# A change to a kernel

A Trainium2 kernel in raw Bass. Each change is traced through the code before it is run; then its result is given, and at the end why.

## The inputs

From the reference program:

~~~python
kernel_name = 'mk_xattn_ffn_d1_seqx_r8_f4d3d4'
~~~

The reference program's inputs, by name, type and shape:

~~~text
x: float32 [64, 64, 256]
ctx_512: float32 [64, 64, 64]
L0_xattn_Wq: float32 [2048, 256]
L0_xattn_w_kc_q: float32 [16, 128, 192]
L0_xattn_w_kc_kv: float32 [16, 128, 64]
L0_xattn_W_qr: float32 [16, 192, 64]
L0_xattn_W_kr: float32 [16, 64, 64]
L0_xattn_Wo: float32 [256, 2048]
L0_ffn_w1: float32 [1024, 256]
L0_ffn_w2: float32 [256, 1024]
~~~

## The kernel

This version passes the check below. Parts that the changes do not touch are left out, as marked.

~~~python
from contextlib import ExitStack
import numpy as np
import concourse.bass as bass
from concourse import mybir
F32 = mybir.dt.float32
F32R = mybir.dt.float32r
BF16 = mybir.dt.bfloat16
I32 = mybir.dt.int32
ALU = mybir.AluOpType
ACT = mybir.ActivationFunctionType
AX = mybir.AxisListType
P = 128
B, S, D = 64, 64, 256
L, DC = 64, 64
H, K = 16, 128
DCQ, R = 192, 64
F = 1024
HP = H // 2
KC = D // P
FC = F // P
NT = B * S // P
BB = 4
NB = B // BB
TB = BB * S
SLOTS = HP * 2
MAGIC = 1.5 * 2.0 ** 23
EPS_LN = 1e-5
EPS_Q = 1e-5
EPS_N = 1e-12
GT = 4
NG = NT // GT
GR = 4
GB = 4
QR = 8
QC = 16
CUBIC = 8.0 / 3.0
RSQRT_SCALE = -0.5 / CUBIC ** 3
RSQRT_OPS = 9
RSTD_STEPS = RSQRT_OPS + 3
KR = 8
YR = 4
GB = 4
LAST = NT + 7
NORM_STEPS = RSQRT_OPS + 4
def build(nc, x, kv, wq, wk_t, wqr, wkr_t, wkv, wo_t, w1_t, w2_t, consts, out):
    with ExitStack() as ctx:
        place = [(nc.sbuf_base + 63) // 64 * 64]
        def sb(name, shape, dt, at=None):
            size = int(np.prod(shape[1:])) * (2 if dt == BF16 else 4)
            where = place[0] if at is None else at[0]
            assert where + size <= nc.sbuf_top, name
            t = nc.alloc_sbuf_tensor_at(name, list(shape), dt, offset=where)
            (place if at is None else at)[0] = where + (size + 63) // 64 * 64
            return t
        xs = sb("xs", [P, NT, D], F32)
        ah = sb("ah", [P, KC, H * DC], F32R)
        al = sb("al", [P, KC, H * DC], F32R)
        bh = sb("bh", [P, HP, D], F32R)
        bl = sb("bl", [P, HP, D], F32R)
        em = sb("em", [P, 2, P], F32R)
        ident = sb("ident", [P, P], F32)
        ones = sb("ones", [P, P], F32)
        w1q = sb("w1q", [P, KC, F], BF16)
        w2q = sb("w2q", [P, FC, D], BF16)
        st6 = sb("st6", [P, 4, 6], F32)
        mv = sb("mv", [P, NT, 2], F32)
        rstd = sb("rstd", [P, NT], F32)
        nmean = sb("nmean", [P, NT], F32)
        xsum = sb("xsum", [P, NT], F32)
        c1 = sb("c1", [P, NT], F32)
        nw = [sb(f"nw{i}", [P, NT], F32) for i in range(4)]
        c2 = sb("c2", [P, NT], F32)
        stat, amax, scl = [sb(n, [P, NB + 1, 4], F32) for n in ("stat", "amax", "scl")]
        wfactor = sb("wfactor", [P, 4], F32)
        rw = [sb(f"rw{i}", [P, 4], F32) for i in range(2)]
        warm = sb("warm", [P, NB], F32)
        wabs = sb("wabs", [P, 2], F32)
        wmean = sb("wmean", [P, 2], F32)
        wscale = sb("wscale", [P, 2], F32)
        base = place[0]
        at = [base]
        kvn = sb("kvn", [P, NT + 1, DC], F32, at)
        kvs = sb("kvs", [P, NT, DC], F32, at)
        kvt = sb("kvt", [P, KR, P], F32, at)
        xh = sb("xh", [P, 2, KC, TB], F32R, at)
        xl = sb("xl", [P, 2, KC, TB], F32R, at)
        xn = sb("xn", [P, 2, D], F32, at)
        shift = sb("shift", [P, 2, 512], F32R, at)
        red = sb("red", [P, 2, P], F32, at)
        free = at[0]
        at = [free]
        qf = sb("qf", [P, 2, HP, TB], F32, at)
        pe32 = sb("pe32", [P, 2, 2, 512], F32, at)
        late = at[0]
        ch = sb("ch", [P, 2, HP, P], F32R, at)
        cl = sb("cl", [P, 2, HP, P], F32R, at)
        cr = sb("cr", [P, HP, P], F32, at)
        rb = sb("rb", [P, 2, 512], F32, at)
        yc = sb("yc", [P, YR, D], F32, at)
        sqj = sb("sqj", [P, F], BF16, at)
        sqx = sb("sqx", [P, D], BF16, at)
        sqs = sb("sqs", [P, 2, D], BF16, at)
        nmax = sb("nmax", [32, 2, 64], F32R, at)
        rs = sb("rs", [P, 2, 64], F32, at)
        ri = sb("ri", [P, 2, 64], F32, at)
        xa = sb("xa", [P, D], F32, at)
        xq = sb("xq", [P, 2, D], BF16, at)
        xqt = sb("xqt", [P, 2, KC, P], BF16, at)
        yo = sb("yo", [P, 2, D], F32, at)
        ffn = at[0]
        g = sb("g", [P, GB, F], F32, at)
        tq = sb("tq", [P, F], F32, at)
        qb = sb("qb", [P, 2, F], BF16, at)
        qt = sb("qt", [P, 2, FC, P], BF16, at)
        wo_s = sb("wo_s", [P, H, D], F32, [late])
        at = [ffn]
        wkv_s = sb("wkv_s", [P, H, DC], F32, at)
        w1_s = sb("w1_s", [P, KC, F], F32, at)
        w2_s = sb("w2_s", [P, FC, D], F32, at)
        wabs_s = sb("wabs_s", [P, F * KC], F32, at)
        wq_s = sb("wq_s", [P, H, D], F32, [free])
        at_s = sb("at_s", [P, HP, D], F32, [free + 4 * H * D])
        at = [late]
        wk_a = sb("wk_a", [P, H, K], F32, at)
        wk_b = sb("wk_b", [P, HP, K], F32, at)
        wqr_b = sb("wqr_b", [P, HP, R], F32, at)
        at = [late + 4 * H * D]
        wkr_s = sb("wkr_s", [P, H, DC], F32, at)
        t_s = sb("t_s", [P, HP, K], F32, at)
        d_s = sb("d_s", [P, 2, HP, DC], F32, at)
        cst = sb("cst", [P, 2 * DC + 3 * P], F32, at)
        assert at[0] <= ffn
        at = [ffn]
        wqr_a = sb("wqr_a", [P, H, R], F32, at)
        kv_s = sb("kv_s", [P, B // 2, DC], F32, at)
        rot = sb("rot", [P, B // 2, DC], F32, at)
        ps = [ctx.enter_context(nc.psum_tensor(f"ps{i}", [P, 512], F32)) for i in range(4)]
        hps = [ctx.enter_context(nc.psum_tensor(f"hps{i}", [P, 1024], F32)) for i in range(2)]
        bank = [ps[0][:, :], ps[1][:, :], ps[2][:, :], ps[3][:, :],
                hps[0][:, 0:512], hps[0][:, 512:1024], hps[1][:, 0:512], hps[1][:, 512:1024]]
        QB, CB, SB, T, O = bank[0:2], bank[2:4], bank[4:6], bank[6], bank[7]
        fw = [T[:, 3 * P + 4 * i:3 * P + 4 * i + 4] for i in range(3)]
        gm = [T[:, 3 * P + 16 + 2 * i:3 * P + 18 + 2 * i] for i in range(2)]
        rinv_d = nc.dram_tensor("rinv_d", [2, 2, 2, 512], F32, kind="Internal").ap()
        names = []
        names += """qr_loaded qr_last_loaded k_loaded k_last_loaded kr_loaded wq_loaded0 wq_loaded1 kv_loaded consts_loaded x_loaded0 x_loaded1
            x_loaded2 x_loaded3 wkv_loaded w1_loaded w2_loaded wo_loaded kv_swapped shift_rows0 shift_rows1 rinv_stored0 rinv_stored1
            rinv_spread xqt_turned0 xqt_turned1 gqt_turned0 gqt_turned1 out_stored0 out_stored1""".split()
        names += """const_set shift_zeroed t_made t_copied d_made d_copied at_made at_copied a_made a_hi a_lo_done rope_steps rope_done kvt_made
            kvt_copied_first bn_stats bn_means x_sums rstd_steps""".split()
        names += """b_made b_hi_done b_lo_done w_abs_sums w_totals w_mean_steps w_scaled w_clipped w_ternary""".split()
        names += """x_normed xt_made xt_hi xt_lo queries q_copied scores quad_maxima red_turned row_maxima shifted exp_done
            quad_sums rinv_steps contexts ctx_divided ctx_hi ctx_lo projected residuals x_centred x_squared x_maxima""".split()
        names += """x_scale_steps x_scaled x_rounded hidden gelu_done g_squared g_maxima
            g_scale_steps norm_steps g_scaled g_rounded products outputs kvt_turned kvt_copied""".split()
        sem = {n: ctx.enter_context(nc.semaphore(n)) for n in names}
        def at_least(e, s, value):
            if value > 0:
                e.wait_ge(s, value)
        def rsqrt(e, v, y, a, t, out, done, n):
            def step(ins, wait=True):
                nonlocal n
                n = n + 1
                ins.then_inc(done, 1)
                if wait:
                    e.wait_ge(done, n)
            step(e.tensor_scalar(y.bitcast(I32), v.bitcast(I32), -0.5, float(0x5F3759DF), ALU.mult, ALU.add))
            step(e.scalar_tensor_tensor(out=t, in0=v, scalar=1.0, in1=y, op0=ALU.mult, op1=ALU.mult))
            step(e.scalar_tensor_tensor(out=a, in0=t, scalar=1.0, in1=y, op0=ALU.mult, op1=ALU.mult), False)
            step(e.scalar_tensor_tensor(out=t, in0=t, scalar=1.0, in1=y, op0=ALU.mult, op1=ALU.mult))
            step(e.scalar_tensor_tensor(out=t, in0=t, scalar=-10.0 / 3.0, in1=a, op0=ALU.add, op1=ALU.mult))
            step(e.scalar_tensor_tensor(out=y, in0=t, scalar=5.0, in1=y, op0=ALU.add, op1=ALU.mult))
            step(e.scalar_tensor_tensor(out=t, in0=v, scalar=1.0, in1=y, op0=ALU.mult, op1=ALU.mult))
            step(e.scalar_tensor_tensor(out=t, in0=t, scalar=1.0, in1=y, op0=ALU.mult, op1=ALU.mult))
            step(e.scalar_tensor_tensor(out=out, in0=t, scalar=-3.0 * CUBIC * CUBIC, in1=y, op0=ALU.add, op1=ALU.mult))
            return n
        XPARTS = [0, 4, 16, 24, NT]
        XLOADS = [0, 4, 16, 24, NT]
        def statistics(dve, first, last):
            for t in range(first, last + 1):
                if t < last:
                    if t >= 4:
                        dve.wait_ge(sem["bn_means"], t - 3)
                    if t in XLOADS[:4]:
                        dve.wait_ge(sem[f"x_loaded{XLOADS.index(t)}"], 16)
                    dve.bn_stats(st6[:, t % 4, :], xs[:, t, :]).then_inc(sem["bn_stats"], 1)
                if t > first:
                    dve.wait_ge(sem["bn_stats"], t)
                    dve.bn_aggr(mv[:, t - 1, :], st6[:, (t - 1) % 4, :]).then_inc(sem["bn_means"], 1)
        def reciprocal_deviations(dve, part):
            c = slice(XPARTS[part], XPARTS[part + 1])
            n = part * RSTD_STEPS + 1
            if part < 2:
                dve.wait_ge(sem["bn_means"], XPARTS[part + 1])
                dve.tensor_scalar(nw[0][:, c], mv[:, c, 1], EPS_LN, None, ALU.add).then_inc(sem["rstd_steps"], 1)
            else:
                dve.wait_ge(sem["x_sums"], 2 * (XPARTS[part + 1] - XPARTS[2]))
                dve.tensor_scalar(nw[0][:, c], mv[:, c, 1], 1.0 / D, EPS_LN, ALU.mult, ALU.add).then_inc(sem["rstd_steps"], 1)
            dve.wait_ge(sem["rstd_steps"], n)
            n = rsqrt(dve, nw[0][:, c], nw[1][:, c], nw[2][:, c], nw[3][:, c], nw[1][:, c], sem["rstd_steps"], n)
            dve.tensor_scalar(rstd[:, c], nw[1][:, c], RSQRT_SCALE, None, ALU.mult).then_inc(sem["rstd_steps"], 1)
            dve.wait_ge(sem["rstd_steps"], n + 1)
            dve.scalar_tensor_tensor(out=nmean[:, c], in0=mv[:, c, 0], scalar=-1.0 if part < 2 else 1.0, in1=rstd[:, c], op0=ALU.mult, op1=ALU.mult).then_inc(sem["rstd_steps"], 1)
        cos_t = cst[:, 0:DC]
        em_c = cst[:, 2 * DC:2 * DC + 2 * P]
        id_c = cst[:, 2 * DC + 2 * P:]
        hd = DC // 2
        def wide(t):
            return t.unsqueeze(1).to_broadcast([P, B // 2, t.shape[-1]])
        LEAST1 = EPS_N ** 2 * EPS_LN * D
        LEAST2 = EPS_N ** 2 / F
        FLOOR1 = EPS_Q * EPS_N * EPS_LN ** 0.5 / D ** 0.5 * D
        FLOOR2 = EPS_Q * EPS_N / F ** 0.5
        def tile(t):
            return 0 <= t < NT
        def turns(n):
            return range(4 * ((n + 2) // 4), 4 * ((n + 2) // 4) + 4) if n % 4 == 2 and n + 2 < NT else ()
        FOLD = [CB[0], CB[1], O, O]
        USES = [("x", 0), ("q", 0, 0), ("q", 0, 1), ("x", 1), ("q", 0, 2), ("q", 0, 3)]
        for n in range(LAST):
            k, b = n // 2 + 1, 2 * (n % 2)
            if n % 2 == 0 and tile(n - 5):
                USES += [("h", n - 5, 0), ("h", n - 5, 1)]
            if k < NB:
                USES.append(("q", k, b))
            if n % 2 and k + 1 < NB:
                USES.append(("x", k + 1))
            if k < NB:
                USES.append(("q", k, b + 1))
            if turns(n):
                USES.append(("k", (n + 2) // 4))
            if n % 2 and tile(n - 5):
                USES += [("h", n - 5, 0), ("h", n - 5, 1)]
        def hscale(a, t):
            return a[:, t // 2, t % 2:t % 2 + 1]
        def gscale(a, t):
            return a[:, t // 2 + 1, 2 + t % 2:3 + t % 2]
        def turn_bank(*use):
            return QB[USES.index(use) % 2]
        def free_bank(pe, *use):
            n = USES.index(use)
            if n >= 2:
                kind, a, *b = USES[n - 2]
                if kind == "q":
                    pe.wait_ge(sem["q_copied"], 4 * a + b[0] + 1)
                if kind == "x":
                    pe.wait_ge(sem["xt_lo"], a + 1)
                if kind == "h":
                    pe.wait_ge(sem["gelu_done"], 2 * a + b[0] + 1)
                if kind == "k":
                    pe.wait_ge(sem["kvt_copied"], a)
        DB = [bank[4], bank[5], bank[0], bank[1]]
        AT = [bank[2], bank[3], bank[6], bank[7]]
        AB = [bank[4], bank[5], bank[2], bank[3]]
        def norm_x(pool, t):
            at_least(pool, sem["xt_made"], t // 2)
            if t in XPARTS[1:4]:
                pool.wait_ge(sem["rstd_steps"], (XPARTS.index(t) + 1) * RSTD_STEPS)
            pool.tensor_scalar(xn[:, t % 2, :], xs[:, t, :], rstd[:, t:t + 1], nmean[:, t:t + 1], ALU.mult, ALU.add).then_inc(sem["x_normed"], 1)
        def x_hi(act, k):
            act.wait_ge(sem["xt_made"], k + 1)
            at_least(act, sem["queries"], 4 * (k - 1))
            act.activation(xh[:, k % 2, :, :], turn_bank("x", k).rearrange("p (c t) -> p c t", t=TB), ACT.Copy).then_inc(sem["xt_hi"], 1)
        def x_t(pe, k):
            pe.wait_ge(sem["x_normed"], 2 * k + 2)
            free_bank(pe, "x", k)
            for c in range(KC):
                for t in range(2):
                    m = pe.transpose(turn_bank("x", k)[:, c * TB + t * P:c * TB + (t + 1) * P], xn[:, t, c * P:(c + 1) * P], ident[:, :])
            m.then_inc(sem["xt_made"], 1)
        def x_lo(dve, k):
            dve.wait_ge(sem["xt_hi"], k + 1)
            dve.tensor_tensor(xl[:, k % 2, :, :].rearrange("p c t -> p (c t)"), turn_bank("x", k),
                              xh[:, k % 2, :, :].bitcast(F32).rearrange("p c t -> p (c t)"), ALU.subtract).then_inc(sem["xt_lo"], 1)
        with nc.Block() as block:
            @block.sync
            def _(sp):
                def shift_rows(u):
                    p = u % 2
                    sp.wait_ge(sem["row_maxima"], u + 1)
                    at_least(sp, sem["shifted"], 2 * (u - 1))
                    for gg in range(2):
                        sp.dma_start(shift[BB * gg:BB * gg + 2, p, :].bitcast(F32).rearrange("b (k s) -> b k s", s=32),
                                     nmax[:, p, 32 * gg:32 * gg + 32].bitcast(F32)).then_inc(sem[f"shift_rows{p}"], 16)
                def rinv_rows(u):
                    p = u % 2
                    sp.wait_ge(sem["rinv_steps"], 2 * u + 2)
                    at_least(sp, sem["rinv_spread"], 32 * (u - 1))
                    for b in range(2):
                        sp.dma_start(rinv_d[p, b, :, :].rearrange("g (k s) -> k g s", s=32),
                                     ri[64 + 16 * b:64 + 16 * b + 16, p, :].rearrange("k (g s) -> k g s", s=32)).then_inc(sem[f"rinv_stored{p}"], 16)
                def rinv_spread(u):
                    p = u % 2
                    sp.wait_ge(sem[f"rinv_stored{p}"], 32 * (u // 2 + 1))
                    at_least(sp, sem["ctx_divided"], 2 * u)
                    for half in range(2):
                        rows = rinv_d[p, :, :, :].rearrange("b g n -> (b g) n")[half:4 - half:3 - 2 * half, :]
                        sp.dma_start(rb[64 * half:64 * half + 64, :, :], rows.partition_broadcast(64)).then_inc(sem["rinv_spread"], 16)
                def turn_x(t):
                    sp.wait_ge(sem["x_rounded"], t + 1)
                    at_least(sp, sem["hidden"], 2 * (t - 1))
                    sp.dma_start_transpose(xqt[:, t % 2, :, :], xq[:, t % 2, :]).then_inc(sem[f"xqt_turned{t % 2}"], 16)
                def turn_g(t):
                    sp.wait_ge(sem["g_rounded"], t + 1)
                    at_least(sp, sem["products"], t - 1)
                    sp.dma_start_transpose(qt[:, t % 2, :, :], qb[:, t % 2, :]).then_inc(sem[f"gqt_turned{t % 2}"], 16)
                def store(t):
                    sp.wait_ge(sem["outputs"], t + 1)
                    sp.dma_start(out[:, t, :], yo[:, t % 2, :]).then_inc(sem[f"out_stored{t % 2}"], 16)
                sp.dma_start(wqr_a[:, :, :], wqr[0:P, :, :]).then_inc(sem["qr_loaded"], 16)
                sp.dma_start(wqr_b[0:R, :, :], wqr[P:DCQ, 0:HP, :]).then_inc(sem["qr_last_loaded"], 16)
                sp.dma_start(wk_b[0:R, :, :], wk_t[P:DCQ, 0:HP, :]).then_inc(sem["k_last_loaded"], 16)
                sp.dma_start(xs[:, 0:XLOADS[1], :], x[:, 0:XLOADS[1], :]).then_inc(sem["x_loaded0"], 16)
                sp.dma_start(wkr_s[0:R, :, :], wkr_t).then_inc(sem["kr_loaded"], 16)
                sp.dma_start(cst[:, 0:2 * DC + 2 * P], consts[:, 0:2 * DC + 2 * P]).then_inc(sem["consts_loaded"], 16)
                sp.dma_start(kv_s[:, :, :], kv).then_inc(sem["kv_loaded"], 16)
                sp.dma_start(id_c, consts[:, 2 * DC + 2 * BB * P:]).then_inc(sem["consts_loaded"], 16)
                sp.dma_start(wq_s[:, HP:H, :], wq[:, HP:H, :]).then_inc(sem["wq_loaded1"], 16)
                sp.dma_start(xs[:, XLOADS[1]:XLOADS[2], :], x[:, XLOADS[1]:XLOADS[2], :]).then_inc(sem["x_loaded1"], 16)
                sp.wait_ge(sem["t_made"], 1)
                sp.dma_start(wkv_s[:, :, :], wkv).then_inc(sem["wkv_loaded"], 16)
                sp.dma_start(wo_s[:, :, :], wo_t).then_inc(sem["wo_loaded"], 16)
                sp.wait_ge(sem["rope_done"], 1)
                sp.dma_start(kvs[0:DC, :, :], kvn[DC:P, 0:NT, :]).then_inc(sem["kv_swapped"], 16)
                sp.dma_start(kvs[DC:P, :, :], kvn[0:DC, 0:NT, :]).then_inc(sem["kv_swapped"], 16)
                sp.dma_start(xs[:, XLOADS[2]:XLOADS[3], :], x[:, XLOADS[2]:XLOADS[3], :]).then_inc(sem["x_loaded2"], 16)
                sp.dma_start(w1_s[:, :, :], w1_t.rearrange("(a p) n -> p a n", p=P)).then_inc(sem["w1_loaded"], 16)
                for n in range(LAST + 1):
                    if tile(n - 7):
                        turn_g(n - 7)
                    if tile(n):
                        shift_rows(n)
                    if tile(n - 1):
                        rinv_rows(n - 1)
                    if n % 2 and tile(n - 5):
                        turn_x(n - 5)
                        turn_x(n - 4)
                    if tile(n - 1):
                        rinv_spread(n - 1)
                    if n == 1:
                        sp.dma_start(w2_s[:, :, :], w2_t.rearrange("(a p) n -> p a n", p=P)).then_inc(sem["w2_loaded"], 16)
                    if n == 2:
                        sp.dma_start(xs[:, XLOADS[3]:XLOADS[4], :], x[:, XLOADS[3]:XLOADS[4], :]).then_inc(sem["x_loaded3"], 16)
                    if tile(n - 8):
                        store(n - 8)
                sp.wait_ge(sem["out_stored0"], 16 * (NT // 2))
                sp.wait_ge(sem["out_stored1"], 16 * (NT // 2))
            @block.gpsimd
            def _(pool):
                def ctx_lo(u, b):
                    pool.wait_ge(sem["ctx_hi"], 2 * u + b + 1)
                    at_least(pool, sem["projected"], u - 1)
                    pool.tensor_tensor(cl[:, u % 2, :, b * S:(b + 1) * S], cr[:, :, b * S:(b + 1) * S],
                                       ch[:, u % 2, :, b * S:(b + 1) * S].bitcast(F32), ALU.subtract).then_inc(sem["ctx_lo"], 1)
                def centre(t):
                    pool.wait_ge(sem["residuals"], t + 1)
                    at_least(pool, sem["x_squared"], t - YR + 1)
                    at_least(pool, sem["x_maxima"], t - YR + 1)
                    at_least(pool, sem["x_scaled"], t - YR + 1)
                    pool.tensor_scalar(yc[:, t % YR, :], xs[:, t, :], -float(D), xsum[:, t:t + 1], ALU.mult, ALU.add).then_inc(sem["x_centred"], 1)
                def x_round(t):
                    pool.wait_ge(sem["x_scale_steps"], 2 * (t // 2 + 1))
                    at_least(pool, sem["x_rounded"], t)
                    pool.tensor_scalar(xa[:, :], yc[:, t % YR, :], c1[:, t:t + 1], MAGIC, ALU.mult, ALU.add).then_inc(sem["x_scaled"], 1)
                    pool.wait_ge(sem["x_scaled"], t + 1)
                    at_least(pool, sem[f"xqt_turned{t % 2}"], 16 * (t // 2))
                    pool.tensor_scalar(xq[:, t % 2, :], xa[:, :], 1.0, -MAGIC, ALU.mult, ALU.add).then_inc(sem["x_rounded"], 1)
                def g_round(t):
                    if t == 0:
                        pool.wait_ge(sem["w_ternary"], 2)
                    pool.wait_ge(sem["g_scale_steps"], 2 * (t // 2 + 1))
                    at_least(pool, sem["g_rounded"], t)
                    pool.tensor_scalar(tq[:, :], g[:, t % GB, :], c2[:, t:t + 1], MAGIC, ALU.mult, ALU.add).then_inc(sem["g_scaled"], 1)
                    pool.wait_ge(sem["g_scaled"], t + 1)
                    at_least(pool, sem[f"gqt_turned{t % 2}"], 16 * (t // 2))
                    pool.tensor_scalar(qb[:, t % 2, :], tq[:, :], 1.0, -MAGIC, ALU.mult, ALU.add).then_inc(sem["g_rounded"], 1)
                def clip_weights(k):
                    pool.wait_ge(sem["w_mean_steps"], 4)
                    w = (w1_s, w2_s)[k]
                    pool.tensor_scalar(w[:, :, :], w[:, :, :], wscale[:, k:k + 1], MAGIC, ALU.mult, ALU.add).then_inc(sem["w_scaled"], 1)
                    pool.wait_ge(sem["w_scaled"], k + 1)
                    pool.tensor_scalar(w[:, :, :], w[:, :, :], MAGIC + 1.0, MAGIC - 1.0, ALU.min, ALU.max).then_inc(sem["w_clipped"], 1)
                pool.memset(ones[:, :], 1.0).then_inc(sem["const_set"], 1)
                pool.memset(shift[:, :, :].bitcast(F32), 0.0).then_inc(sem["shift_zeroed"], 1)
                pool.memset(red[:, :, :], 1.0).then_inc(sem["const_set"], 2)
                pool.wait_ge(sem["rstd_steps"], RSTD_STEPS)
                for t in range(2):
                    norm_x(pool, t)
# ... lines 389 to 407 left out
            def _(act):
                def q_out(k, b):
                    act.wait_ge(sem["queries"], 4 * k + b + 1)
                    at_least(act, sem["scores"], 2 * (k - 1))
                    act.activation(qf[:, k % 2, 2 * b:2 * b + 2, :], turn_bank("q", k, b).rearrange("p (h t) -> p h t", t=TB), ACT.Copy).then_inc(sem["q_copied"], 1)
                def kvt_out(m):
                    act.wait_ge(sem["kvt_turned"], m)
                    at_least(act, sem["scores"], 4 * m - 3)
                    act.activation(kvt[:, 4 * m % KR:4 * m % KR + 4, :], turn_bank("k", m).rearrange("p (i c) -> p i c", c=P), ACT.Copy).then_inc(sem["kvt_copied"], 1)
                def exp(u, b):
                    act.wait_ge(sem["shifted"], 2 * u + b + 1)
                    at_least(act, sem["contexts"], u - 1)
                    at_least(act, sem["quad_sums"], 2 * u + b - 3)
                    act.activation(pe32[:, u % 2, b, :], SB[b], ACT.Exp).then_inc(sem["exp_done"], 1)
                def ctx_hi(u, b):
                    act.wait_ge(sem["ctx_divided"], 2 * u + b + 1)
                    at_least(act, sem["projected"], u - 1)
                    act.activation(ch[:, u % 2, :, b * S:(b + 1) * S], cr[:, :, b * S:(b + 1) * S], ACT.Copy).then_inc(sem["ctx_hi"], 1)
                def square_x(t):
                    act.wait_ge(sem["x_centred"], t + 1)
                    at_least(act, sem["x_squared"], t)
                    act.activation(sqx[:, :], yc[:, t % YR, :], ACT.Square, scale=float(D) ** -0.5, accum_out=hscale(stat, t)).then_inc(sem["x_squared"], 1)
                def gelu(t, half):
                    act.wait_ge(sem["hidden"], 2 * t + half + 1)
                    if t in (1, 3) and half == 0:
                        act.wait_ge(sem["w_ternary"], (t + 1) // 2)
                    if half == 0:
                        act.wait_ge(sem["norm_steps"], NORM_STEPS * (t // 2 + 1))
                        at_least(act, sem["g_scaled"], t - GB + 1)
                        at_least(act, sem["g_maxima"], t - GB + 1)
                        at_least(act, sem["g_squared"], t - GB + 1)
                    act.activation(g[:, t % GB, 512 * half:512 * half + 512], turn_bank("h", t, half), ACT.Gelu, scale=hscale(scl, t)).then_inc(sem["gelu_done"], 1)
                def square_g(t):
                    act.wait_ge(sem["gelu_done"], 2 * t + 2)
                    at_least(act, sem["g_squared"], t)
                    act.activation(sqj[:, :], g[:, t % GB, :], ACT.Square, scale=float(F) ** -0.5, accum_out=gscale(stat, t)).then_inc(sem["g_squared"], 1)
                def w_sum(k):
                    w, s = ((w1_s, "w1_loaded"), (w2_s, "w2_loaded"))[k]
                    act.wait_ge(sem[s], 16)
                    at_least(act, sem["w_abs_sums"], k)
                    act.activation(wabs_s[:, :], w[:, :, :].rearrange("p a n -> p (a n)"), ACT.Abs,
                                   accum_out=wabs[:, k:k + 1]).then_inc(sem["w_abs_sums"], 1)
                def ternary(k):
                    act.wait_ge(sem["w_clipped"], k + 1)
                    w, q = ((w1_s, w1q), (w2_s, w2q))[k]
                    act.activation(q[:, :, :].rearrange("p a n -> p (a n)"), w[:, :, :].rearrange("p a n -> p (a n)"), ACT.Copy, bias=-MAGIC).then_inc(sem["w_ternary"], 1)
                def sums(first, last):
                    for t in range(first, last):
                        if t in XLOADS[2:4]:
                            act.wait_ge(sem[f"x_loaded{XLOADS.index(t)}"], 16)
                        at_least(act, sem["x_sums"], 2 * (t - XPARTS[2]) - 2)
                        act.activation(sqs[:, t % 2, :], xs[:, t, :], ACT.Copy, scale=-1.0 / D, accum_out=mv[:, t, 0:1]).then_inc(sem["x_sums"], 1)
                        act.wait_ge(sem["x_sums"], 2 * (t - XPARTS[2]) + 1)
                        act.activation(sqs[:, t % 2, :], xs[:, t, :], ACT.Square, bias=mv[:, t, 0:1], accum_out=mv[:, t, 1:2]).then_inc(sem["x_sums"], 1)
                def b_hi(q):
                    act.wait_ge(sem["b_made"], q + 1)
                    act.activation(bh[:, 2 * q:2 * q + 2, :], FOLD[q].rearrange("p (h d) -> p h d", d=D), ACT.Copy).then_inc(sem["b_hi_done"], 1)
# ... lines 465 to 476 left out
                                       ACT.Copy).then_inc(sem["d_copied"], 1)
# ... lines 478 to 538 left out
            def _(pe):
                def kv_t(m):
                    free_bank(pe, "k", m)
                    for i in range(4):
                        ins = pe.transpose(turn_bank("k", m)[:, i * P:(i + 1) * P], kvn[:, 4 * m + i:4 * m + i + 2, :].rearrange("p j d -> p (j d)"), ident[:, :])
                    ins.then_inc(sem["kvt_turned"], 1)
# ... lines 545 to 586 left out
                def shifts(u):
                    if u == 0:
                        pe.wait_ge(sem["shift_zeroed"], 1)
                    pe.wait_ge(sem[f"shift_rows{u % 2}"], 32 * (u // 2 + 1))
                    for b in range(2):
                        pe.matmul(SB[b], em[:, b, :], shift[:, u % 2, :], start=False, stop=True, skip_group_check=True).then_inc(sem["shifted"], 1)
                def contexts(u):
                    pe.wait_ge(sem["exp_done"], 2 * u + 2)
                    at_least(pe, sem["ctx_divided"], 2 * u)
                    for b in range(2):
                        for gg in range(2):
                            src, dst = slice(64 * (gg ^ b), 64 * (gg ^ b) + 64), slice(64 * gg, 64 * gg + 64)
                            m = pe.matmul(CB[b][dst, :], (kvn, kvs)[gg][src, u, :], pe32[src, u % 2, b, :], start=True, stop=True, skip_group_check=True)
                    m.then_inc(sem["contexts"], 1)
                def project(u, half):
                    if half == 0:
                        pe.wait_ge(sem["ctx_lo"], 2 * u + 2)
                        at_least(pe, sem["outputs"], u - 4)
                        at_least(pe, sem["residuals"], u)
                    for hp in range(half * HP // 2, (half + 1) * HP // 2):
                        c_h, c_l = ch[:, u % 2, hp, :], cl[:, u % 2, hp, :]
                        pe.matmul(O[:, 0:D], c_h, bh[:, hp, :], start=(hp == 0), stop=False)
                        pe.matmul(O[:, 0:D], c_h, bl[:, hp, :], start=False, stop=False)
                        m = pe.matmul(O[:, 0:D], c_l, bh[:, hp, :], start=False, stop=(hp == HP - 1))
                    if half == 1:
                        m.then_inc(sem["projected"], 1)
                def fold_out(q):
                    if q == 3:
                        pe.wait_ge(sem["b_lo_done"], 3)
                    for j in range(2):
                        for gg in range(2):
                            h = 2 * (2 * q + j) + gg
                            m = pe.matmul(FOLD[q][gg * DC:(gg + 1) * DC, j * D:(j + 1) * D], wkv_s[:, h, :], wo_s[:, h, :], start=True, stop=True,
                                          skip_group_check=True)
                    m.then_inc(sem["b_made"], 1)
                def up(t, half):
                    pe.wait_ge(sem[f"xqt_turned{t % 2}"], 16 * (t // 2 + 1))
                    if t == 0 and half == 0:
                        pe.wait_ge(sem["w_ternary"], 1)
                    free_bank(pe, "h", t, half)
                    for c in range(KC):
                        m = pe.matmul(turn_bank("h", t, half), xqt[:, t % 2, c, :], w1q[:, c, 512 * half:512 * half + 512], start=(c == 0), stop=(c == KC - 1))
                    m.then_inc(sem["hidden"], 1)
                def down(t):
                    pe.wait_ge(sem[f"gqt_turned{t % 2}"], 16 * (t // 2 + 1))
                    pe.wait_ge(sem["residuals"], min(t + 5, NT))
                    if t == 0:
                        pe.wait_ge(sem["w_ternary"], 2)
                    at_least(pe, sem["outputs"], t)
                    for c in range(FC):
                        m = pe.matmul(O[:, D:2 * D], qt[:, t % 2, c, :], w2q[:, c, :], start=(c == 0), stop=(c == FC - 1))
                    m.then_inc(sem["products"], 1)
# ... lines 639 to 666 left out
                        pe.wait_ge(sem["d_copied"], 2 * (j // 4) + 2)
# ... lines 668 to 684 left out
                for q in range(2):
                    for i in range(4):
                        u = 4 * q + i if 4 * q + i < KR - 1 else NT - 1
                        m = pe.transpose(bank[6 + q][:, i * P:(i + 1) * P], kvn[:, u:u + 2, :].rearrange("p j d -> p (j d)"), ident[:, :])
                    m.then_inc(sem["kvt_made"], 1)
# ... lines 690 to 727 left out
                    if n == 0:
                        fold_out(1)
                    if turns(n):
                        kv_t((n + 2) // 4)
                    if tile(n - 1):
                        if n == 1:
                            pe.wait_ge(sem["b_lo_done"], 2)
                            pe.wait_ge(sem["kv_swapped"], 32)
                        contexts(n - 1)
                    if tile(n - 7):
                        down(n - 7)
                    if n % 2 and tile(n - 5):
                        up(n - 5, 0)
                        up(n - 5, 1)
            @block.vector
            def _(dve):
                def quadrant_max(u, b):
                    if b == 0:
                        dve.wait_ge(sem["scores"], u + 1)
                        if u == 0:
                            dve.wait_ge(sem["const_set"], 5)
                    dve.tensor_reduce(red[:, u % 2, 16 * b:16 * b + 16], SB[b].rearrange("p (k s) -> p k s", s=32), AX.X, ALU.max,
                                      apply_transpose=True).then_inc(sem["quad_maxima"], 1)
                def quadrant_sum(u, b):
                    dve.wait_ge(sem["exp_done"], 2 * u + b + 1)
                    if b == 0:
                        at_least(dve, sem["red_turned"], u)
                    dve.tensor_reduce(red[:, (u + 1) % 2, 64 + 16 * b:80 + 16 * b], pe32[:, u % 2, b, :].rearrange("p (k s) -> p k s", s=32),
                                      AX.X, ALU.add, apply_transpose=True).then_inc(sem["quad_sums"], 1)
                def row_max(u):
                    dve.wait_ge(sem["red_turned"], u + 1)
                    at_least(dve, sem[f"shift_rows{u % 2}"], 32 * (u // 2))
                    dve.tensor_reduce(nmax[:, u % 2, :].rearrange("p (g s) -> p g s", s=32),
                                      T[0:32, 0:P].rearrange("p (g a s) -> p g s a", g=2, a=2), AX.X, ALU.max, negate=True).then_inc(sem["row_maxima"], 1)
                def row_sum(u):
                    hi = slice(64, 96)
                    dve.wait_ge(sem["red_turned"], u + 2)
                    dve.tensor_reduce(rs[hi, u % 2, :].rearrange("p (g s) -> p g s", s=32),
                                      T[hi, 0:P].rearrange("p (g a s) -> p g s a", g=2, a=2), AX.X, ALU.add).then_inc(sem["rinv_steps"], 1)
                    dve.wait_ge(sem["rinv_steps"], 2 * u + 1)
                    at_least(dve, sem[f"rinv_stored{u % 2}"], 32 * (u // 2))
                    dve.reciprocal(ri[hi, u % 2, :], rs[hi, u % 2, :]).then_inc(sem["rinv_steps"], 1)
                def divide(u, b):
                    if b == 0:
                        dve.wait_ge(sem["contexts"], u + 1)
                        dve.wait_ge(sem["rinv_spread"], 32 * (u + 1))
                        at_least(dve, sem["ctx_lo"], 2 * u)
                    dve.tensor_tensor(cr[:, :, b * S:(b + 1) * S], CB[b].rearrange("p (h s) -> p h s", s=S),
                                      rb[:, b, :].rearrange("p (h s) -> p h s", s=S), ALU.mult).then_inc(sem["ctx_divided"], 1)
                def residual(t):
                    dve.wait_ge(sem["projected"], t + 1)
                    dve.scalar_tensor_tensor(out=xs[:, t, :], in0=O[:, 0:D], scalar=1.0, in1=xs[:, t, :], op0=ALU.mult, op1=ALU.add,
                                             accum_out=xsum[:, t:t + 1]).then_inc(sem["residuals"], 1)
                def x_max(t):
                    dve.wait_ge(sem["x_centred"], t + 1)
                    dve.tensor_reduce(hscale(amax, t), yc[:, t % YR, :], AX.X, ALU.max, apply_absolute_value=True).then_inc(sem["x_maxima"], 1)
                def x_scale(p):
                    c = slice(2 * p, 2 * p + 2)
                    dve.wait_ge(sem["x_maxima"], 2 * p + 2)
                    dve.tensor_scalar(gm[0], amax[:, p, 0:2], FLOOR1, -1.0 / 127.0, ALU.max, ALU.mult).then_inc(sem["x_scale_steps"], 1)
                    dve.wait_ge(sem["x_scale_steps"], 2 * p + 1)
                    dve.reciprocal(c1[:, c], gm[0]).then_inc(sem["x_scale_steps"], 1)
                def g_max(t):
                    dve.wait_ge(sem["gelu_done"], 2 * t + 2)
                    dve.tensor_reduce(gscale(amax, t), g[:, t % GB, :], AX.X, ALU.max, apply_absolute_value=True).then_inc(sem["g_maxima"], 1)
                def g_scale(p):
                    c = slice(2 * p, 2 * p + 2)
                    dve.wait_ge(sem["g_maxima"], 2 * p + 2)
                    dve.tensor_scalar(gm[1], amax[:, p + 1, 2:4], FLOOR2, 1.0 / 127.0, ALU.max, ALU.mult).then_inc(sem["g_scale_steps"], 1)
                    dve.wait_ge(sem["g_scale_steps"], 2 * p + 1)
                    dve.reciprocal(c2[:, c], gm[1]).then_inc(sem["g_scale_steps"], 1)
                def norms(j):
                    c = slice(2 if j >= NB else 0, 2 if j < 1 else 4)
                    v, y, a, t, r, m, s = fw[0][:, c], rw[0][:, c], rw[1][:, c], fw[1][:, c], fw[2][:, c], amax[:, j, c], scl[:, j, c]
                    done, n = sem["norm_steps"], NORM_STEPS * j
                    if j < NB:
                        dve.wait_ge(sem["x_squared"], 2 * j + 2)
                        dve.wait_ge(sem["x_maxima"], 2 * j + 2)
                    if j >= 1:
                        dve.wait_ge(sem["g_squared"], 2 * j)
                        dve.wait_ge(sem["g_maxima"], 2 * j)
                    at_least(dve, done, n)
                    dve.tensor_scalar(fw[0][:, 0:2], stat[:, min(j, NB - 1), 0:2], LEAST1, None, ALU.max).then_inc(done, 1)
                    dve.tensor_scalar(fw[0][:, 2:4], stat[:, j, 2:4] if j else stat[:, 0, 0:2], LEAST2, None, ALU.max).then_inc(done, 1)
                    dve.wait_ge(done, n + 2)
                    rsqrt(dve, v, y, a, t, r, done, n + 2)
                    dve.scalar_tensor_tensor(out=t, in0=r, scalar=RSQRT_SCALE, in1=m, op0=ALU.mult, op1=ALU.mult).then_inc(done, 1)
                    dve.wait_ge(done, n + NORM_STEPS - 1)
                    dve.scalar_tensor_tensor(out=s, in0=t, scalar=EPS_Q, in1=wfactor[:, c], op0=ALU.max, op1=ALU.mult).then_inc(done, 1)
                def finish(t):
                    dve.wait_ge(sem["products"], t + 1)
                    dve.wait_ge(sem["norm_steps"], NORM_STEPS * (t // 2 + 2))
                    at_least(dve, sem[f"out_stored{t % 2}"], 16 * (t // 2))
                    dve.scalar_tensor_tensor(out=yo[:, t % 2, :], in0=O[:, D:2 * D], scalar=gscale(scl, t),
                                             in1=xs[:, t, :], op0=ALU.mult, op1=ALU.add).then_inc(sem["outputs"], 1)
                def w_means():
                    dve.wait_ge(sem["w_totals"], 1)
                    total = T[:, 2 * P:2 * P + 2]
                    dve.tensor_scalar(wmean[:, 0:2], total, 1.0 / (F * D), EPS_Q, ALU.mult, ALU.max).then_inc(sem["w_mean_steps"], 1)
                    for k in range(2):
                        dve.tensor_scalar(wfactor[:, 2 * k:2 * k + 2], total[:, k:k + 1].to_broadcast([P, 2]), 1.0 / (F * D * 127.0), EPS_Q / 127.0,
                                          ALU.mult, ALU.max).then_inc(sem["w_mean_steps"], 1)
                    dve.wait_ge(sem["w_mean_steps"], 1)
                    dve.reciprocal(wscale[:, :], wmean[:, 0:2]).then_inc(sem["w_mean_steps"], 1)
                    dve.wait_ge(sem["w_mean_steps"], 4)
                def b_lo(q):
                    dve.wait_ge(sem["b_hi_done"], q + 1)
                    dve.tensor_tensor(bl[:, 2 * q:2 * q + 2, :].rearrange("p h d -> p (h d)"), FOLD[q],
                                      bh[:, 2 * q:2 * q + 2, :].bitcast(F32).rearrange("p h d -> p (h d)"), ALU.subtract).then_inc(sem["b_lo_done"], 1)
                def a_lo(q):
                    dve.wait_ge(sem["a_hi"], q + 1)
                    o = slice((q // 2) * 512, (q // 2 + 1) * 512)
                    dve.tensor_tensor(al[:, q % 2, o], AB[q], ah[:, q % 2, o].bitcast(F32), ALU.subtract).then_inc(sem["a_lo_done"], 1)
                statistics(dve, 0, XPARTS[1])
                reciprocal_deviations(dve, 0)
                dve.wait_ge(sem["kv_loaded"], 16)
                dve.wait_ge(sem["consts_loaded"], 32)
                dve.tensor_copy(ident[:, :], id_c).then_inc(sem["const_set"], 1)
                dve.tensor_copy(em[:, :, :], em_c.rearrange("p (b c) -> p b c", c=P)).then_inc(sem["const_set"], 1)
                dve.tensor_tensor(kvn[:, 0:NT, :], kv_s[:, :, :], wide(cos_t), ALU.mult).then_inc(sem["rope_steps"], 1)
                dve.tensor_tensor(rot[:, :, 0:hd], kv_s[:, :, hd:DC], wide(cst[:, DC:DC + hd]), ALU.mult).then_inc(sem["rope_steps"], 1)
                dve.tensor_tensor(rot[:, :, hd:DC], kv_s[:, :, 0:hd], wide(cst[:, DC + hd:2 * DC]), ALU.mult).then_inc(sem["rope_steps"], 1)
                dve.wait_ge(sem["rope_steps"], 3)
                dve.tensor_tensor(kvn[:, 0:NT, :], kvn[:, 0:NT, :], rot[:, :, :], ALU.add).then_inc(sem["rope_done"], 1)
                dve.wait_ge(sem["rope_done"], 1)
                dve.tensor_copy(kvn[:, NT, :], kvn[:, 0, :]).then_inc(sem["rope_done"], 1)
                for q in range(4):
                    a_lo(q)
                    if q == 1:
                        x_lo(dve, 0)
                dve.wait_ge(sem["kvt_made"], 2)
                dve.tensor_copy(kvt[:, 4:8, :], bank[7].rearrange("p (i c) -> p i c", c=P)).then_inc(sem["kvt_copied_first"], 1)
                statistics(dve, XPARTS[1], 12)
                x_lo(dve, 1)
                statistics(dve, 12, XPARTS[2])
                for n in range(LAST):
                    k = n // 2 + 1
                    if tile(n):
                        quadrant_max(n, 0)
                        quadrant_max(n, 1)
                    if tile(n - 4):
                        x_max(n - 4)
                    if tile(n):
                        row_max(n)
                    if tile(n - 1):
                        row_sum(n - 1)
                    if n % 2 and tile(n - 5):
                        x_scale((n - 5) // 2)
                    if tile(n - 2):
                        divide(n - 2, 0)
                        divide(n - 2, 1)
                    if n % 2 and k + 1 < NB:
                        x_lo(dve, k + 1)
                    if n == 3:
                        w_means()
                    if n % 2 and 0 <= (n - 5) // 2 < NB + 1:
                        norms((n - 5) // 2)
                    if tile(n - 3):
                        residual(n - 3)
                    if n % 2 == 0 and tile(n - 6):
                        g_max(n - 6)
                        g_max(n - 5)
                        g_scale((n - 6) // 2)
                        if tile(n - 7):
                            finish(n - 7)
                    if n == 0:
                        reciprocal_deviations(dve, 1)
                    if n in (6, 14):
                        reciprocal_deviations(dve, 2 + n // 14)
                    if tile(n):
                        quadrant_sum(n, 0)
                        quadrant_sum(n, 1)
                    if tile(n - 7) and (n % 2 or not tile(n - 6)):
                        finish(n - 7)
                    if n == 0:
                        b_lo(0)
                    if n < 3:
                        b_lo(n + 1)
def _constants():
    inv = (1.0 / np.float32(10000.0) ** (np.arange(0, DC, 2, dtype=np.float32) / np.float32(DC))).astype(np.float32)
    a = np.arange(L, dtype=np.float32)[:, None] * inv[None, :]
    sin, cos = np.repeat(np.sin(a), 2, axis=-1), np.repeat(np.cos(a), 2, axis=-1)
    sin[:, :DC // 2] *= -1
    c = np.zeros((P, 2 * DC + 2 * BB * P + P), np.float32)
    c[:, 0:DC], c[:, DC:2 * DC] = np.tile(cos, (2, 1)), np.tile(sin, (2, 1))
    for b in range(BB):
        for gg in range(2):
            at = 2 * DC + b * P + gg * 64
            c[BB * gg + b, at:at + 64] = 1
            at += BB * P
            c[BB * gg + b, at:at + 64] = 1
            c[2 * BB + BB * gg + b, at:at + 64] = 1
    c[:, 2 * DC + 2 * BB * P:] = np.eye(P, dtype=np.float32)
    return c
def kernel(x, ctx_512, L0_xattn_Wq, L0_xattn_w_kc_q, L0_xattn_w_kc_kv, L0_xattn_W_qr, L0_xattn_W_kr, L0_xattn_Wo, L0_ffn_w1, L0_ffn_w2):
    import concourse.bacc as _bacc
    from concourse.bass_utils import run_bass_kernel_spmd as _run
    def lay(a, shape, axes):
        return np.ascontiguousarray(np.asarray(a).reshape(shape).transpose(axes))
    ins = {
        "x": lay(x, (NT, P, D), (1, 0, 2)),
        "kv": lay(ctx_512, (B // 2, P, DC), (1, 0, 2)),
        "wq": lay(L0_xattn_Wq, (H, K, D), (1, 0, 2)),
        "wk_t": lay(L0_xattn_w_kc_q, (H, K, DCQ), (2, 0, 1)),
        "wqr": lay(L0_xattn_W_qr, (H, DCQ, R), (1, 0, 2)),
        "wkr_t": lay(L0_xattn_W_kr, (H, DC, R), (2, 0, 1)),
        "wkv": lay(L0_xattn_w_kc_kv, (H, K, DC), (1, 0, 2)),
        "wo_t": lay(L0_xattn_Wo, (D, H, K), (2, 1, 0)),
        "w1_t": lay(L0_ffn_w1, (F, D), (1, 0)),
        "w2_t": lay(L0_ffn_w2, (D, F), (1, 0)),
        "consts": _constants(),
    }
    nc = _bacc.Bacc("TRN2", target_bir_lowering=False, num_devices=1)
    aps = {n: nc.dram_tensor(n, a.shape, mybir.dt.from_np(a.dtype), kind="ExternalInput").ap() for n, a in ins.items()}
    aps["out"] = nc.dram_tensor("out", (P, NT, D), F32, kind="ExternalOutput").ap()
    build(nc, **aps)
    r = _run(nc, [ins], core_ids=[0])
    got = np.asarray(r.results[0]["out"])
    return np.ascontiguousarray(got.transpose(1, 0, 2)).reshape(B, S, D)
~~~

## The check

Each version is built for the chip and then run in the instruction-level simulator with its race detector on. The run must end, and the outputs must be finite and agree with the reference within bounds. A version can fail by a data race, a semaphore race, a deadlock, NaN or inf, wrong values, a read of memory that it has not written, or a refusal by the build. The simulator fills memory that was never written with NaN and refuses most reads of bytes that still belong to an earlier tile.

## Change 1, to the kernel above

~~~diff
--- before.py
+++ after.py
@@ -68,7 +68,7 @@
         nmean = sb("nmean", [P, NT], F32)
         xsum = sb("xsum", [P, NT], F32)
         c1 = sb("c1", [P, NT], F32)
-        nw = [sb(f"nw{i}", [P, NT], F32) for i in range(4)]
+        nw = [sb(f"nw{i}", [P, 12], F32) for i in range(2)]
         c2 = sb("c2", [P, NT], F32)
         stat, amax, scl = [sb(n, [P, NB + 1, 4], F32) for n in ("stat", "amax", "scl")]
         wfactor = sb("wfactor", [P, 4], F32)
@@ -189,16 +189,20 @@
                     dve.bn_aggr(mv[:, t - 1, :], st6[:, (t - 1) % 4, :]).then_inc(sem["bn_means"], 1)
         def reciprocal_deviations(dve, part):
             c = slice(XPARTS[part], XPARTS[part + 1])
+            w = XPARTS[part + 1] - XPARTS[part]
+            v, t, r = [T[:, 3 * P + 32 + 16 * i:3 * P + 32 + 16 * i + w] for i in range(3)]
+            y, a = nw[0][:, 0:w], nw[1][:, 0:w]
             n = part * RSTD_STEPS + 1
+            at_least(dve, sem["rstd_steps"], n - 1)
             if part < 2:
                 dve.wait_ge(sem["bn_means"], XPARTS[part + 1])
-                dve.tensor_scalar(nw[0][:, c], mv[:, c, 1], EPS_LN, None, ALU.add).then_inc(sem["rstd_steps"], 1)
+                dve.tensor_scalar(v, mv[:, c, 1], EPS_LN, None, ALU.add).then_inc(sem["rstd_steps"], 1)
             else:
                 dve.wait_ge(sem["x_sums"], 2 * (XPARTS[part + 1] - XPARTS[2]))
-                dve.tensor_scalar(nw[0][:, c], mv[:, c, 1], 1.0 / D, EPS_LN, ALU.mult, ALU.add).then_inc(sem["rstd_steps"], 1)
+                dve.tensor_scalar(v, mv[:, c, 1], 1.0 / D, EPS_LN, ALU.mult, ALU.add).then_inc(sem["rstd_steps"], 1)
             dve.wait_ge(sem["rstd_steps"], n)
-            n = rsqrt(dve, nw[0][:, c], nw[1][:, c], nw[2][:, c], nw[3][:, c], nw[1][:, c], sem["rstd_steps"], n)
-            dve.tensor_scalar(rstd[:, c], nw[1][:, c], RSQRT_SCALE, None, ALU.mult).then_inc(sem["rstd_steps"], 1)
+            n = rsqrt(dve, v, y, a, t, r, sem["rstd_steps"], n)
+            dve.tensor_scalar(rstd[:, c], r, RSQRT_SCALE, None, ALU.mult).then_inc(sem["rstd_steps"], 1)
             dve.wait_ge(sem["rstd_steps"], n + 1)
             dve.scalar_tensor_tensor(out=nmean[:, c], in0=mv[:, c, 0], scalar=-1.0 if part < 2 else 1.0, in1=rstd[:, c], op0=ALU.mult, op1=ALU.mult).then_inc(sem["rstd_steps"], 1)
         cos_t = cst[:, 0:DC]
~~~

### Trace

1. The diff, hunk by hunk.
 - Hunk 1: `nw` shrinks from four [P, 32] F32 tiles to two [P, 12] tiles, so SBUF use falls.
 - Hunk 2: `reciprocal_deviations` takes width `w`. It puts v, t and r in `T` (bank 6, the first half of `hps[1]`) from columns 416, 432 and 448. y and a move to `nw[0]` and `nw[1]` at columns 0:w. It adds `at_least(dve, sem["rstd_steps"], n - 1)`. The arithmetic and the increments are redirected but not recounted.

2. Shapes. XPARTS is 0, 4, 16, 24, 32, so w is 4, 12, 8, 8. The largest w, 12, equals the new `nw` width. In T the regions are at most 416:428, 432:444 and 448:460, all under 512. `fw` holds 384:388, 388:392 and 392:396, and `gm` holds 400:402 and 402:404. `red` turns use 0:128 and the weight totals use 256:258. No columns overlap within the main loop.

3. Is `nw` used elsewhere? In the printed lines only this function names it, so no stale nw[2] or nw[3] remains there. SBUF shrinks, so space needs no sum.

4. Semaphore count. One add, nine `rsqrt` steps (RSQRT_OPS = 9), the scale and nmean give 12 = RSTD_STEPS. Part 0 has n = 1. The rsqrt returns 10, the wait on n + 1 = 11 is met by the scale, and nmean makes 12. Part 1 begins by waiting for 12, part 2 for 24, part 3 for 36. Each value is reached earlier on the same queue, so there is no deadlock. Reuse of y, a, v, t and r across parts is closed by this added line.

5. Operand legality. The Trainium skill says a VectorE instruction may take at most one tensor input from PSUM. The rsqrt pairs are v with y, t with y, t with y, t with a, t with y, v with y, t with y, t with y. Each has one PSUM and one SBUF input. The integer seed reads v alone and writes SBUF y. The scale reads r alone. All PSUM writes are 4-byte. `a` is written without a wait after it, but the next step but one reads it after `e.wait_ge(done, n)` counts both, so that read is ordered. Legal throughout.

6. Bank 6 in the main loop: can PE write T while part 1 runs at n = 0? DVE issues quadrant_max(0), then row_max(0), which waits `red_turned` 1, and later part 1. The next turn of `red` needs the maxima of tile 1, which DVE issues after part 1; the exact PE wait is in left-out lines. The same position covers parts 2 and 3 at n = 6 and 14: row_max(n) has consumed turn n, and quadrant_max(n + 1) is still behind. The last T access of each part is the scale, and nmean follows `dve.wait_ge(sem["rstd_steps"], n + 1)`, so T is finished with before later increments.

7. The weight totals also write T. Both absolute sums need `w2_loaded`, whose DMA SP issues at n = 1 after `shift_rows(1)` has waited `row_maxima` 2. DVE reaches row_max(1) after part 1, and `w_means` consumes the totals at n = 3, before part 2. The PE line is left out, but with both sums as inputs the order holds.

8. Part 0 is the odd one: it runs before the loop, directly after `statistics(dve, 0, XPARTS[1])`. Who else uses bank 6 then? First, `kvt_made` transposes into `bank[6 + q]`, all 512 columns of bank 6 for q = 0. These read kvn, written after part 0 on DVE and announced by `rope_done`; part 0's last T read has completed by its n + 1 wait. That user is ordered through the rope if PE waits on it, as the data requires.

9. Second, `AT = [bank[2], bank[3], bank[6], bank[7]]` holds the products counted by `at_made`. By shape, at_s [P, 8, 256] is 2048 columns, four banks of two head pairs each, so AT[2] would take pairs 4 and 5 in bank 6, columns 416:460 included. Does anything order that with part 0?

10. The inputs on that chain are wk, wqr, wkr and wq by DMA, with copies `t_copied`, `d_copied` and `at_copied`. The DVE block is printed in full and increments none of these, and GpSimd cannot reach PSUM; `d_copied` is visibly an ACT increment. Part 0 in turn waits only `x_loaded0`, `bn_stats`, `bn_means` and `rstd_steps`. It waits neither `at_made` nor `at_copied`. So DVE gives no wait making part 0 later than the AT writes.

11. Could PE be behind part 0 by another path? `ident` and `x_normed` come after part 0, and both are PE inputs for transposes. The AT products are plain products; the transposes of at_s come after their copy. x_t(0) uses QB[0] = bank 0 = DB[2], so it belongs after the d copies. The visible wait `pe.wait_ge(sem["d_copied"], 2 * (j // 4) + 2)` puts the second half of d at j = 4, the same point where AT[2] begins. A transpose placed before it is thus unlikely, though the PE order there is left out.

12. Consequence. With no edge, PE may write bank 6 (and ACT read it for `at_copied`) beside the DVE writes of v, t and r on all 128 partitions. The Trainium skill says two engines on one bank and quadrant collide even at disjoint columns; here the columns overlap as well. In the old code part 0 stayed in SBUF, so no such ordering was needed. A late x load could also let DVE overwrite AT columns before their copy, but the unordered access comes first.

13. Weighing. Counts, widths, operands and main-loop bank use close. The remaining place is part 0 in T against the setup products in AT[2]: no printed wait orders them, and only an unseen wait could. The forecast is a data race on bank 6 during setup, with moderate uncertainty from the left-out PE lines.

Verdict before the run: it fails with a data race (chance of passing: 30 in 100).

### Result

The version failed with a data race.

~~~text
PsumBankConflict: PSUM bank conflict (core 0): PE WRITE(hps1) and the earlier DVE READ(hps1) both use PSUM bank 6, partitions 0-31, and nothing orders them: the earlier instruction is DVE instruction #19 and engine PE is only synchronized with DVE instructions through #0.
Prior Instruction I-6091 : DVE TensorScalarPtr wait:S[rstd_steps]>=10 out=[dt.float32@rstd_61_set:[[32, 128], [1, 4]]] in=[dt.float32@hps1_set+448:[[1024, 128], [1, 4]], -0.026367187500000007] op0=AluOpType.mult reverse0=False op1=AluOpType.bypass reverse1=False apply_transpose=False is_tensor_scalar_addr=False is_scalar_tensor_tensor=False is_tensor_tensor_scan=False negate_second_output=False  update:S[rstd_steps]++1
Current Instruction I-2896 :  PE Matmult wait:S[d_copied]>=4 out=[dt.float32@hps1_set:[[1024, 64], [1, 256]]] in=[dt.float32@wq_s_112_set+2048:[[4096, 128], [1, 256]], dt.float32@d_s_119_set+256:[[1024, 128], [1, 64]]] start_tensor_calc=True stop_tensor_calc=True tile_size=(128, 64) tile_position=(0, 0) 
~~~

## Trying a fix

Steps 9 to 12 found it. The PE WRITE(hps1), I-2896 behind `S[d_copied]>=4`, is the first product into AT[2]; the DVE READ(hps1) at +448, I-6091 behind `S[rstd_steps]>=10`, is part 0's scale reading `r`. PE must wait for part 0 before AT[2].

~~~diff
--- before.py
+++ after.py
@@ -670,4 +670,5 @@
                         pe.wait_ge(sem[f"wq_loaded{j // 4}"], 16)
                         pe.wait_ge(sem["d_copied"], 2 * (j // 4) + 2)
+                        at_least(pe, sem["rstd_steps"], RSTD_STEPS * (j // 4))
                     for e in range(2):
                         m = pe.matmul(AT[j // 2][DC * e:DC * e + DC, (j % 2) * D:(j % 2 + 1) * D], d_s[:, e, j, :], wq_s[:, 2 * j + e, :],
~~~

At j = 4 PE now waits for rstd_steps 12, so every part 0 access to T precedes AT[2]. Part 0 needs only the first x load and DVE's own steps, so no cycle arises; part 1 waits for 12 before its first increment, so the count is safe. Later parts sit between a consumed turn of `red` and the next maxima. The remaining risk is a left-out PE use of bank 6 that lacks such an edge, which seems small. Chance of passing: 88 in 100.

The patched version passed the check.

The run confirms that the added wait cures the race in the check; the patched version was not run on a chip. All four parts stay in `T`. PE gives up its freedom to start `AT[2]` before part 0 ends, the first x load included. The message bears out "first product into AT[2]" and "At j = 4": I-2896 reads `wq_s` at +2048, which is head 8, and `d_s` at +256, which is `j` = 4 with `e` = 0. The order of the later parts against PE rests on waits in left-out lines.

## Why change 1 failed

The PSUM page of the Trainium skill decides by bank and quadrant, not by address, so accesses by two engines to one bank and quadrant need an order between them even where their columns differ. Before the change, the four `nw` tiles in SBUF kept this arithmetic out of bank 6, and no wait between part 0 and the setup products was needed.

A chip is exposed too (not run): the skill says overlapping accesses raise `PSUM_COLLISION` and can return wrong data, if the timing makes them meet.

The trace in hindsight. Steps 9 to 12 decided it. Step 7 is false: "Both absolute sums need `w2_loaded`"; `w_sum(0)` waits `w1_loaded`, and only `w_sum(1)` waits `w2_loaded`. Its conclusion stands, because totals of both need the second sum.

Step 12's overlapping columns hold for the bank as a whole: the matmul line in the fix's diff puts `j` = 5 at columns 256:512 of `AT[2]`. The reported pair is disjoint, since its product writes columns 0:256. Step 11's "unlikely" was a guess over left-out PE lines, and the message settles it: no edge past DVE #0. Steps 6 to 8 also leaned on unprinted PE waits; the patched version keeps all four parts in `T` and passes, in the simulator only.

To carry over. When scratch moves from SBUF into a PSUM bank, check every call of the helper, the setup call included, against every alias of that bank, and find a wait, or a chain of waits, that orders each two accesses by different engines to the same quadrant, even where their columns differ.
